# A change to a kernel

A Trainium2 kernel in raw Bass. Each change is traced through the code before it is run; then its result is given, and at the end why.

## The inputs

The reference program's inputs, by name, type and shape:

~~~text
x: float32 [16, 128, 128]
ctx_1024: float32 [16, 128, 128]
fside_Bx16xSxS2_0: float32 [16, 16, 128, 128]
L0_xattn_Wq: float32 [128, 128]
L0_xattn_bq: float32 [128]
L0_xattn_Wk: float32 [128, 128]
L0_xattn_bk: float32 [128]
L0_xattn_Wv: float32 [128, 128]
L0_xattn_bv: float32 [128]
L0_xattn_Wo: float32 [128, 128]
L0_xattn_bo: float32 [128]
L0_ffn_ln1_g: float32 [128]
L0_ffn_ln1_b: float32 [128]
L0_ffn_ln2_g: float32 [128]
L0_ffn_ln2_b: float32 [128]
L0_ffn_wq: float32 [128, 128]
L0_ffn_bq: float32 [128]
L0_ffn_wk: float32 [128, 128]
L0_ffn_bk: float32 [128]
L0_ffn_wv: float32 [128, 128]
L0_ffn_bv: float32 [128]
L0_ffn_wo: float32 [128, 128]
L0_ffn_bo: float32 [128]
L0_ffn_gate_w: float32 [128, 8]
L0_ffn_gate_b: float32 [8]
L0_ffn_w1: float32 [8, 128, 512]
L0_ffn_b1: float32 [8, 512]
L0_ffn_w2: float32 [8, 512, 128]
L0_ffn_b2: float32 [8, 128]
~~~

## The kernel

This version passes the check below. Parts that the changes do not touch are left out, as marked.

~~~python
import numpy as np
from contextlib import ExitStack
import concourse.bass as bass
from concourse import mybir
B, S, D = 16, 128, 128
NH, HD = 16, 8
E, F = 8, 512
FC = F // 128
EPS = 1e-5
SCALE = HD ** -0.5
G = 4
NG = NH // G
PAIR = 2 * S
NPAIR = B // 2
UNROLL = 4
NT = 3
ROWS = NT * NT * HD
KROWS = 96
VC = 32
# ... lines 20 to 25 stand in the diff
    if not isinstance(value, int) or value > 0:
        eng.wait_ge(sem, value)
        if apart is not None and not isinstance(value, int):
            eng.sem_inc(apart, 1)
class Step:
    def __init__(self, eng, layer, t):
        fixed = isinstance(t, int)
        snap = (lambda v: v) if fixed else eng.snap
        self.layer, self.t = layer, t
# ... lines 35 to 39 left out
    def group(self, k, g):
        return self.groups + (B * NG * self.layer + k * NG + g)
    def maxuse(self, k, g):
        return self.maxes + (B * PERM_M * (self.layer - 1) + k * PERM_M + g)
    def pair(self, j):
        return self.t * 2 + (NPAIR * self.layer + j)
# ... lines 46 to 52 stand in the diff
        def sb(name, shape, dt=f32):
            return ctx.enter_context(nc.sbuf_tensor(name, shape, dt))
        def sem(name):
            return ctx.enter_context(nc.semaphore(name))
        x_sb = sb("x_sb", [128, B, D])
        y_sb = sb("y_sb", [128, B, D])
        xn = sb("xn", [128, 2, 2, D])
# ... lines 60 to 63 left out
        ctx_in = sb("ctx_in", [128, 2, 2, D])
        hT = sb("hT", [128, 2, 2, PAIR])
        qk = sb("qk", [128, 2, PAIR])
        rest = sb("rest", [128, 2, PAIR])
        parts = sb("parts", [128, 2, NT, 2, PAIR], bf16)
# ... lines 69 to 74 stand in the diff
        maxT = sb("maxT", [128, 2, 128], bf16)
        outT = sb("outT", [128, 2, NG * S])
        rowsum_inv = sb("rowsum_inv", [128, NH])
        att = sb("att", [128, D])
        attT = sb("attT", [128, S])
# ... lines 80 to 89 left out
        cols = sb("cols", [128, 8])
        xbq_scaled = sb("xbq_scaled", [128, 1])
        rows = sb("rows", [128, 4, D])
        gate_w = sb("gate_w", [128, E])
# ... lines 94 to 102 stand in the diff
        is_best = sb("is_best", [128, B, E])
        expert_no = sb("expert_no", [128, E])
# ... lines 105 to 111 stand in the diff
        mbk = [ctx.enter_context(nc.psum_tensor(f"max_bank{i}", [128, G * S], f32)) for i in range(2)]
# ... lines 113 to 118 stand in the diff
        s_x = sem("x_loaded")
        s_w = sem("weights_loaded")
        s_moe = sem("expert_weights_loaded")
# ... lines 122 to 125 left out
        s_out = sem("out_stored")
        s_pool_const = sem("pool_constants")
# ... lines 128 to 133 left out
        s_xn = sem("xn_ready")
        s_t = sem("transposed")
        s_hT = sem("hT_ready")
        s_qkp = sem("qk_products")
        s_qk = sem("qk_ready")
        s_hi = sem("high_parts")
        s_r1 = sem("first_rest")
        s_mid = sem("middle_parts")
        s_lo = sem("low_parts")
        s_resbias = sem("residual_biased")
        s_vp = sem("v_products")
# ... lines 145 to 148 left out
        s_mparts = sem("max_parts")
        s_e = sem("scores_ready")
# ... lines 151 to 157 left out
        s_atr = sem("attention_transposed")
        s_attT = sem("attT_ready")
        s_oproj = sem("out_projected")
# ... lines 161 to 174 stand in the diff
                st = Step(eng, layer, t)
                for k in range(UNROLL):
                    slot(st, k, last)
# ... lines 178 to 183 stand in the diff
            sp.dma_start(x_sb[:, 0:4, :], xr[:, 0:4, :]).then_inc(s_x, 16)
            sp.dma_start(x_sb[:, 4:B, :], xr[:, 4:B, :]).then_inc(s_x, 16)
            for k in wx:
                sp.dma_start(wx[k][:], a["w_" + k]).then_inc(s_w, 16)
            sp.dma_start(wxo[:].rearrange("p d n -> p (d n)"),
                         bass.AP(tensor=a["w_xo"].tensor, offset=a["w_xo"].offset,
                                 ap=[[0, TQ], [HD * D, TR], [1, HD * D]])).then_inc(s_w, 16)
            sp.dma_start(cols[:], a["cols"]).then_inc(s_w, 16)
# ... lines 192 to 222 left out
            def load_ctx(first, i, pair_no):
                wait(sp, s_t, pair_no - 1)
                sp.dma_start(ctx_in[:, i, :, :],
                             a["ctx"][bass.ds(first, 2)].rearrange("b s d -> s b d")).then_inc(s_ctx[i], 16)
            sp.wait_ge(s_dve_const, 1)
            for layer in (SELF, CROSS, FFN):
                z = Step(sp, layer, 0)
                if layer == CROSS:
                    for n in range(3):
                        load_bias(n, z.batch(n), n, 0)
                    for j in range(2):
                        load_ctx(2 * j, j, z.pair(j))
# ... lines 235 to 242 stand in the diff
                def slot(st, k, last):
                    j = k // 2
                    if layer == CROSS and not (last and k >= 1):
                        load_bias(st.first + (k + 3), st.batch(k + 3), (k + 3) % 4, 0)
                    if k % 2 == 0:
                        if not (last and j == 1):
                            read_stack(layer, st.turn(j + 1), (j + 1) % 2, st.pair(j + 1))
                        if not last:
                            if layer == CROSS:
# ... lines 252 to 262 stand in the diff
            nc.gpsimd.memset(minus_half[:], -0.5).then_inc(s_pool_const, 1)
            nc.gpsimd.memset(causal[:], 0.0).then_inc(s_pool_const, 1)
            nc.gpsimd.memset(pick[:], 0.0).then_inc(s_pool_const, 1)
            nc.gpsimd.memset(in_block[:], 1.0).then_inc(s_pool_const, 1)
            pool.wait_ge(s_pool_const, 5)
            nc.gpsimd.affine_select(out=ident[:], in_=ident[:], compare_op=ALU.not_equal, fill=1.0, base=0,
                                    pattern=[[-1, 128]], channel_multiplier=1).then_inc(s_pool_const, 1)
            nc.gpsimd.affine_select(out=causal[:], in_=causal[:], compare_op=ALU.is_ge, fill=MASKED, base=0,
                                    pattern=[[1, S]], channel_multiplier=-1).then_inc(s_pool_const, 1)
            nc.gpsimd.affine_select(out=pick[:], in_=pick[:], compare_op=ALU.not_equal, fill=1.0, base=0,
                                    pattern=[[-1, NH], [0, S]], channel_multiplier=1).then_inc(s_pool_const, 1)
            nc.gpsimd.affine_select(out=in_block[:], in_=in_block[:], compare_op=ALU.is_ge, fill=0.0, base=0,
                                    pattern=[[-TR, TQ]], channel_multiplier=1).then_inc(s_pool_const, 1)
            pool.wait_ge(s_pool_const, 9)
            nc.gpsimd.affine_select(out=in_block[:], in_=in_block[:], compare_op=ALU.is_ge, fill=0.0, base=TR - 1,
                                    pattern=[[TR, TQ]], channel_multiplier=-1).then_inc(s_pool_const, 1)
            nc.gpsimd.affine_select(out=pick[:], in_=pick[:], compare_op=ALU.not_equal, fill=1.0, base=-NH,
# ... lines 280 to 285 stand in the diff
                nc.gpsimd.tensor_scalar(vareps[:], meanvar[:, :, 1], EPS, None, ALU.add).then_inc(s_ve, 1)
                wait(pool, s_ve, norm_no + 1)
                nc.gpsimd.tensor_tensor(rstd[:], vareps[:], minus_half[:], ALU.pow).then_inc(s_rstd, 1)
            def norm_no(st, j):
                return st.pair(j) if st.layer < FFN else (st.t * 4 + (2 * NPAIR + 2 * j))
            def start_pair(st, j):
# ... lines 292 to 294 left out
                if st.layer != SELF:
# ... lines 296 to 298 left out
                    for s in range(2):
                        r = res[:, st.first + (2 * j + s), :]
                        last = nc.gpsimd.tensor_tensor(r, r, row, ALU.add)
# ... lines 302 to 315 left out
            for layer in (SELF, CROSS, FFN):
# ... lines 317 to 323 left out
                def slot(st, k, last):
# ... lines 325 to 327 left out
                    if k % 2 == 1:
                        if layer == SELF and not (last and j == 1):
                            self_values(st, j + 1)
# ... lines 331 to 341 stand in the diff
                return nc.tensor.matmul(o, lhsT, rhs, start=start, stop=stop, **kw)
            def tr(o, src, stop=True):
                return nc.tensor.matmul(o, src, ident[:], start=True, stop=stop, is_transpose=True)
            def transposes(st, j):
                i = j % 2
                wait(pe, s_xn, st.pair(j) * 2 + 2)
                if st.layer == SELF:
                    wait(pe, s_r1, st.pair(j))
# ... lines 350 to 357 left out
            def qk_products(st, j):
                i, key_side = j % 2, 1 if st.layer == CROSS else 0
                wq, wk = ("xq", "xk") if st.layer == CROSS else ("fq", "fk")
                wait(pe, s_hT, st.pair(j) + 1 - NPAIR)
                mm(pb[:, 0:PAIR], wx[wq][:], hT[:, i, 0, :])
                mm(pb[:, PAIR:2 * PAIR], wx[wk][:], hT[:, i, key_side, :]).then_inc(s_qkp, 1)
            def v_products(st, j):
                i, key_side = j % 2, 1 if st.layer == CROSS else 0
                wv = wx["xv" if st.layer == CROSS else "fv"]
                for s in range(2):
                    last = mm(pb[:, s * S:(s + 1) * S], hT[:, i, key_side, s * S:(s + 1) * S], wv[:])
                last.then_inc(s_vp, 1)
            def score_maxes(st, k, g):
                wait(pe, s_mfree, st.maxuse(k, g) + (1 - 2 + MFREE_CREDIT))
                if g == 0:
                    wait(pe, s_stack[k // 2 % 2], st.turn(k // 2) * READS + READS)
                i, s, bank = k // 2 % 2, k % 2, mbk[(k * PERM_M + g) % 2]
                for h in range(G):
                    last = mm(bank[:, h * S:(h + 1) * S],
                              stack[:, i, 0, g * G + h, s * S:(s + 1) * S], stack[:, i, 1, g * G + h, s * S:(s + 1) * S])
                last.then_inc(s_mp, 1)
            def max_transposed(st, k):
                wait(pe, s_mparts, st.batch(k) + (1 - B))
                wait(pe, s_mfree, st.maxuse(k, NG) + (1 - 2 + MFREE_CREDIT))
                bank = mbk[(k * PERM_M + NG) % 2]
                nc.tensor.transpose(bank[:].bitcast(bf16)[:, 0:128], maxparts[:], identb[:]).then_inc(s_mp, 1)
# ... lines 384 to 419 left out
            def attention_transposed(st, k):
                wait(pe, s_att, st.batch(k) + 1)
                tr(fb[:, 0:S], att[:]).then_inc(s_atr, 1)
            def out_projected(st, k):
# ... lines 424 to 429 left out
                else:
                    wait(pe, s_attT, st.batch(k) + (1 - 2 * B))
# ... lines 432 to 438 stand in the diff
            for layer in (SELF, CROSS, FFN):
                z = Step(pe, layer, 0)
                full = layer != SELF
                for j in range(2):
                    if layer == CROSS and j == 0:
                        pe.wait_ge(s_r1, NPAIR)
                    if layer == FFN and j == 0:
                        pe.wait_ge(s_v, 2 * B)
# ... lines 447 to 449 left out
                    if full:
                        qk_products(z, j)
                        wait(pe, s_qk, z.pair(j) + 1 - NPAIR)
                    if full and j == 0:
                        v_products(z, 0)
                if full:
# ... lines 456 to 530 stand in the diff
                i = j % 2
                wait(act, s_t, st.pair(j) + 1)
                wait(act, s_vp, st.pair(j) - NPAIR - 1)
                if st.layer == CROSS:
                    nc.scalar.copy(hT[:, i, :, :].rearrange("p a k -> p (a k)"), pb[:]).then_inc(s_hT, 1)
                else:
                    nc.scalar.activation(hT[:, i, 0, :], pb[:, 0:PAIR], ACT.Identity,
                                         bias=cols[:, 5:6], scale=cols[:, 4:5]).then_inc(s_hT, 1)
# ... lines 539 to 558 left out
            def middle_parts(st, j):
                i, n = j % 2, 1 if st.layer == SELF else 2
                wait(act, s_r1, st.pair(j) + 1)
                nc.scalar.copy(parts[:, i, 1, 0:n, :], rest[:, 0:n, :]).then_inc(s_mid, 1)
            def exponentials(st, k, g):
                wait(act, s_e, st.group(k, g) + 1)
                wait(act, s_pv, st.group(k, g) + (1 - 4 + PV_CREDIT))
                nc.scalar.activation(probs[:, g, :], sbk[g % 2][:], ACT.Exp,
                                     scale=1.0 if st.layer == CROSS else SCALE).then_inc(s_p, 1)
            def take_out(st, k):
                wait(act, s_pv, st.group(k, NG) + PV_CREDIT)
                wait(act, s_otr, st.batch(k) + (1 - 2 + OTR_CREDIT))
                nc.scalar.copy(outT[:, k % 2, :], obk[k % 2][:]).then_inc(s_oevac, 1)
            def take_attT(st, k):
                wait(act, s_atr, st.batch(k) + (1 - 2 * B))
# ... lines 574 to 579 stand in the diff
                full = layer != SELF
                for j in range(2):
                    if full:
                        take_hT(z, j)
# ... lines 584 to 628 stand in the diff
            nc.vector.memset(vaug[:], 0.0).then_inc(s_chain, 1)
# ... lines 630 to 643 stand in the diff
            def row_stats(src, no):
                wait(dve, s_rstd, no, s_apart_dve)
                for s in range(2):
                    last = nc.vector.bn_stats(stats[:, s, :], src(s))
                last.then_inc(s_stats, 1)
                wait(dve, s_stats, no + 1, s_apart_dve)
                for s in range(2):
                    nc.vector.bn_aggr(meanvar[:, s, :], stats[:, s, :]).then_inc(s_mv, 1)
            def normalise(dst, src, no, sem_done):
                wait(dve, s_mv, no * 2 + 2)
                wait(dve, s_rstd, no + 1)
                for s in range(2):
                    nc.vector.tensor_scalar(dst(s), src(s), meanvar[:, s, 0:1], rstd[:, s:s + 1],
                                            ALU.subtract, ALU.mult).then_inc(sem_done, 1)
# ... lines 658 to 661 left out
            def xn_rows(j):
                return lambda s: xn[:, j % 2, s, :]
# ... lines 664 to 687 left out
            def take_values(st, j):
                wait(dve, s_vp, st.pair(j) + 1 - NPAIR)
                wait(dve, s_pv, (st.pair(j) * 2 - 2) * NG + PV_CREDIT)
                row = rows[:, 0 if st.layer == CROSS else 2, :]
                for s in range(2):
                    nc.vector.tensor_tensor(vaug[:, (2 * j + s) % UNROLL, :, 0:HD],
                                            pb[:, s * S:(s + 1) * S].rearrange("p (h d) -> p h d", d=HD),
                                            row.rearrange("p (h d) -> p h d", d=HD), ALU.add).then_inc(s_v, 1)
# ... lines 696 to 710 left out
            def max_parts(st, k):
                wait(dve, s_mfree, st.maxuse(k, NG) + MFREE_CREDIT)
                nc.vector.tensor_scalar(maxparts[:, 0:NH], rowmax[:], -1.0, None, ALU.mult).then_inc(s_mhi, 1)
                wait(dve, s_mhi, st.batch(k) + (1 - B))
                nc.vector.scalar_tensor_tensor(out=maxparts[:, NH:2 * NH], in0=rowmax[:], scalar=-1.0,
                                               in1=maxparts[:, 0:NH], op0=ALU.mult,
                                               op1=ALU.subtract).then_inc(s_mparts, 1)
# ... lines 718 to 750 left out
            for layer in (SELF, CROSS, FFN):
# ... lines 752 to 755 left out
                for j in range(2):
# ... lines 757 to 760 left out
                    if full and j == 0:
                        take_values(z, 0)
                if full:
                    for g in range(NG):
# ... lines 765 to 834 stand in the diff
    g = {k: np.ascontiguousarray(v) for k, v in inputs.items()}
    x_ = lambda n: g["L0_xattn_" + n]
    f_ = lambda n: g["L0_ffn_" + n]
    arrays = {
        "x": g["x"], "ctx": g["ctx_1024"], "bias": g["fside_Bx16xSxS2_0"],
        "w_xq": x_("Wq").T, "w_xk": x_("Wk").T, "w_xv": x_("Wv").T, "w_xo": x_("Wo").T,
        "w_fq": f_("wq"), "w_fk": f_("wk"), "w_fv": f_("wv"), "w_fo": f_("wo"),
        "cols": np.stack([x_("bq"), x_("bk"), f_("bq"), f_("bk"), f_("ln1_g"), f_("ln1_b"),
# ... lines 843 to 849 stand in the diff
    aps = {k: nc.dram_tensor("in_" + k, v.shape, mybir.dt.from_np(v.dtype), kind="ExternalInput").ap()
           for k, v in arrays.items()}
    out = nc.dram_tensor("out", (B, S, D), mybir.dt.float32, kind="ExternalOutput").ap()
# ... lines 853 to 855 left out
~~~

## The check

Each version is built for the chip and then run in the instruction-level simulator with its race detector on. The run must end, and the outputs must be finite and agree with the reference within bounds. A version can fail by a data race, a semaphore race, a deadlock, NaN or inf, wrong values, a read of memory that it has not written, or a refusal by the build. The simulator fills memory that was never written with NaN and refuses most reads of bytes that still belong to an earlier tile.

## Change 1, to the kernel above

~~~diff
--- before.py
+++ after.py
@@ -20,6 +20,10 @@
 MASKED = -1e30
 TR = D // HD
 TQ = S // TR
+TILE = 128
+NTILES = B * S // TILE + E - 1
+TBUF = 4
+WIDTH = 2 * D + 1
 SELF, CROSS, FFN = 0, 1, 2
 PERM_M = NG + 1
 def wait(eng, sem, value, apart=None):
@@ -46,7 +50,7 @@
     def turn(self, j):
         return self.t + (NPAIR // 2 * self.layer + j // 2)
 def build(nc, a, out):
-    f32, bf16 = mybir.dt.float32, mybir.dt.bfloat16
+    f32, bf16, i32 = mybir.dt.float32, mybir.dt.bfloat16, mybir.dt.int32
     ALU, ACT, AX = mybir.AluOpType, mybir.ActivationFunctionType, mybir.AxisListType
     ctx = ExitStack()
     with ctx:
@@ -69,6 +73,7 @@
         stack = sb("stack", [KROWS, 2, 2, NH, PAIR], bf16)
         vaug = sb("vaug", [128, UNROLL, NH, VC])
         bias_in = sb("bias_in", [128, 4, NH, S])
+        rows_out = bias_in[:].rearrange("p a h k -> p (a h k)")[:, 0:B * WIDTH].rearrange("p (b w) -> p b w", w=WIDTH)
         probs = sb("probs", [128, NG, G * S])
         rowmax = sb("rowmax", [128, NH])
         maxparts = sb("maxparts", [128, 128], bf16)
@@ -94,9 +99,8 @@
         gate_b = sb("gate_b", [128, E])
         w1 = sb("w1", [128, E, F])
         w2 = sb("w2", [128, E, FC, D])
-        b1 = sb("b1", [128, E, FC])
-        b2 = sb("b2", [1, E, D])
-        ones_row = sb("ones_row", [1, S])
+        b1_rows = sb("b1_rows", [128, E, F])
+        b2_rows = sb("b2_rows", [128, E, D])
         hn2T = sb("hn2T", [128, B * S])
         logits = sb("logits", [128, B, E])
         best = sb("best", [128, B])
@@ -105,7 +109,23 @@
         place = sb("place", [128, B, E])
         first_best = sb("first_best", [128, B])
         onehot = sb("onehot", [128, B, E])
-        mid = sb("mid", [128, 2, FC, S])
+        before = sb("before", [128, 128])
+        ones = sb("ones", [128, 128])
+        prefix = sb("prefix", [128, 2, B // 2 + B, E])
+        tile_ends = sb("tile_ends", [128, B])
+        over_end = sb("over_end", [128, E, B])
+        starts = sb("starts", [128, 2, E // 2 + E])
+        place_in = sb("place_in", [128, B, E])
+        position = sb("position", [128, B])
+        position_i = sb("position_i", [128, B], i32)
+        tile_no = sb("tile_no", [128, NTILES])
+        started = sb("started", [1, NTILES, E])
+        tile_expert = sb("tile_expert", [1, NTILES])
+        tile_expert_i = sb("tile_expert_i", [1, NTILES], i32)
+        filler = sb("filler", [128, WIDTH])
+        tile_in = vaug[:].rearrange("p b h c -> p (b h c)")[:, 0:TBUF * WIDTH].rearrange("p (b w) -> p b w", w=WIDTH)
+        hn2T_tile, moe = xn[:, 0, :, :], xn[:, 1, :, :]
+        mid, midT = probs[:, 0:2, :], probs[:, 2:4, :]
         pb = ctx.enter_context(nc.psum_tensor("prep_bank", [128, 512], f32))
         fb = ctx.enter_context(nc.psum_tensor("finish_bank", [128, 512], f32))
         sbk = [ctx.enter_context(nc.psum_tensor(f"score_bank{i}", [128, G * S], f32)) for i in range(2)]
@@ -113,6 +133,7 @@
         obk = [ctx.enter_context(nc.psum_tensor(f"out_bank{i}", [128, NG * S], f32)) for i in range(2)]
         scratch = nc.dram_tensor("parts_scratch", (2, 2, NT, HD, NH, PAIR), bf16, kind="Internal").ap()
         row_elems = NH * PAIR
+        routed = nc.dram_tensor("routed_rows", (NTILES * TILE, WIDTH), f32, kind="Internal").ap()
         WRITES, READS = 2 * NT * 16, (NT + 1) * 16
         s_apart_dve = sem("waited_apart_dve")
         s_apart_pool = sem("waited_apart_pool")
@@ -161,14 +182,26 @@
         s_res = sem("residual_done")
         s_g = sem("gate_products")
         s_hn2 = sem("hn2T_ready")
-        s_rr = sem("residuals_summed")
+        s_copied = sem("rows_copied")
+        s_rr = sem("rows_summed")
         s_chain = sem("gate_chain")
+        s_rank = sem("rank_products")
+        s_route = sem("positions_ready")
+        s_fill = sem("filler_written")
+        s_routed = sem("rows_routed")
+        s_tile = [sem(f"tile_loaded{i}") for i in range(TBUF)]
+        s_stored = [sem(f"tile_stored{i}") for i in range(TBUF)]
+        s_xT = sem("tile_transposed")
+        s_tT = sem("hn2T_tile_ready")
         s_up = sem("hidden_products")
-        s_mid2 = sem("hidden_ready")
+        s_mid2 = sem("hidden_biased")
+        s_midp = sem("hidden_transposed")
+        s_midT = sem("midT_ready")
         s_dn = sem("expert_output")
-        s_acc = sem("expert_added")
+        s_moe_out = sem("moe_ready")
+        s_sum = sem("tile_summed")
         P_CREDIT, PV_CREDIT, OEV_CREDIT, OTR_CREDIT, RES_CREDIT, MFREE_CREDIT = 2, 4, 2, 2, 1, 2
-        DN_CREDIT, ACC_CREDIT = 2, 2
+        SUM_CREDIT, COPY_CREDIT = 1, 1
         block = ctx.enter_context(nc.Block())
         def steps(eng, layer, slot):
             def body(t, last):
@@ -178,6 +211,15 @@
             with eng.Fori(0, B // UNROLL - 1) as t:
                 body(t, False)
             body(B // UNROLL - 1, True)
+        def tile_slots(eng, slot):
+            slot(0, 0)
+            with eng.Fori(0, (NTILES - 3) // TBUF) as t:
+                for k in range(1, TBUF + 1):
+                    slot(eng.snap(t * TBUF + k), k)
+            for s in range(NTILES - 2, NTILES + 1):
+                slot(s, s)
+        def due(s, k, ahead):
+            return 0 <= s + ahead < NTILES if isinstance(s, int) else True
         @block.sync
         def _(sp):
             xr = a["x"].rearrange("b s d -> s b d")
@@ -235,8 +277,11 @@
                 if layer == SELF:
                     sp.dma_start(w1[:], a["w1"].rearrange("e h f -> h e f")).then_inc(s_moe, 16)
                     sp.dma_start(w2[:], a["w2"].rearrange("e (c p) h -> p e c h", p=128)).then_inc(s_moe, 16)
-                    sp.dma_start(b1[:], a["b1"]).then_inc(s_moe, 16)
-                    sp.dma_start(b2[:], a["b2"]).then_inc(s_moe, 16)
+                    sp.dma_start(b1_rows[:], a["b1"].partition_broadcast(128)).then_inc(s_moe, 16)
+                    sp.dma_start(b2_rows[:], a["b2"].partition_broadcast(128)).then_inc(s_moe, 16)
+                    sp.wait_ge(s_pool_const, 18)
+                    sp.dma_start(routed.rearrange("(t p) w -> p t w", p=TILE),
+                                 filler[:].unsqueeze(1).to_broadcast([128, NTILES, WIDTH])).then_inc(s_fill, 16)
                 write_parts(layer, z.turn(0), 0, z.pair(0))
                 read_stack(layer, z.turn(0), 0, z.pair(0))
                 write_parts(layer, z.turn(1), 1, z.pair(1))
@@ -252,11 +297,17 @@
                                 load_ctx(st.first + 2 * (j + 2), j, st.pair(j + 2))
                             write_parts(layer, st.turn(j + 2), j, st.pair(j + 2))
                 steps(sp, layer, slot)
-            outr = out.rearrange("b s d -> s b d")
-            with sp.Fori(0, B // 2) as t:
-                sp.wait_ge(s_acc, t * (2 * E) + (2 * E + ACC_CREDIT))
-                sp.dma_start(outr[:, bass.ds(t * 2, 2), :], x_sb[:, bass.ds(t * 2, 2), :]).then_inc(s_out, 16)
-            sp.wait_ge(s_out, 16 * (B // 2))
+            sp.wait_ge(s_routed, 16 * B)
+            def load_tile(i, buf):
+                wait(sp, s_stored[buf], (i - buf) * (16 // TBUF))
+                sp.dma_start(tile_in[:, buf, :], routed[bass.ds(i * TILE, TILE), :]).then_inc(s_tile[buf], 16)
+            for i in range(TBUF - 1):
+                load_tile(i, i)
+            with sp.Fori(0, (NTILES - TBUF + 1) // TBUF) as t:
+                for k in range(TBUF):
+                    load_tile(sp.snap(t * TBUF + (TBUF - 1 + k)), (TBUF - 1 + k) % TBUF)
+            for i in range(TBUF):
+                sp.wait_ge(s_stored[i], 16 * ((NTILES - 1 - i) // TBUF + 1))
         @block.gpsimd
         def _(pool):
             nc.gpsimd.memset(ident[:], 0.0).then_inc(s_pool_const, 1)
@@ -280,6 +331,17 @@
                                     pattern=[[-1, NH], [0, S]], channel_multiplier=1).then_inc(s_pool_const, 1)
             nc.gpsimd.iota(expert_no[:], pattern=[[1, E]], base=0, channel_multiplier=0,
                            allow_small_or_imprecise_dtypes=True).then_inc(s_pool_const, 1)
+            nc.gpsimd.memset(before[:], 1.0).then_inc(s_pool_const, 1)
+            nc.gpsimd.memset(filler[:], 0.0).then_inc(s_pool_const, 1)
+            nc.gpsimd.iota(tile_ends[:], pattern=[[TILE, B]], base=0, channel_multiplier=0,
+                           allow_small_or_imprecise_dtypes=True).then_inc(s_pool_const, 1)
+            nc.gpsimd.iota(tile_no[:], pattern=[[1, NTILES]], base=0, channel_multiplier=0,
+                           allow_small_or_imprecise_dtypes=True).then_inc(s_pool_const, 1)
+            pool.wait_ge(s_pool_const, 16)
+            nc.gpsimd.affine_select(out=before[:], in_=before[:], compare_op=ALU.is_gt, fill=0.0, base=0,
+                                    pattern=[[1, 128]], channel_multiplier=-1).then_inc(s_pool_const, 1)
+            nc.gpsimd.iota(filler[:].bitcast(i32)[:, 2 * D:WIDTH], pattern=[[0, 1]], base=B * S,
+                           channel_multiplier=1).then_inc(s_pool_const, 1)
             pool.wait_ge(s_w, 16 * 15)
             def inverse_deviation(norm_no):
                 wait(pool, s_mv, norm_no * 2 + 2, s_apart_pool)
@@ -331,11 +393,33 @@
                         if not last:
                             low_parts(st, j + 2)
                 steps(pool, layer, slot)
+            pool.wait_ge(s_e, 2 * B * NG)
+            nc.gpsimd.iota(rows_out.bitcast(i32)[:, :, 2 * D], pattern=[[S, B]], base=0,
+                           channel_multiplier=1).then_inc(s_rr, 1)
             with pool.Fori(0, NPAIR) as t:
                 inverse_deviation(t + 4 * NPAIR)
-                pool.wait_ge(s_hn2, t + 1)
-                last = nc.gpsimd.tensor_tensor(x_sb[:, bass.ds(t * 2, 2), :], x_sb[:, bass.ds(t * 2, 2), :],
-                                               y_sb[:, bass.ds(t * 2, 2), :], ALU.add).then_inc(s_rr, 1)
+                nc.gpsimd.tensor_tensor(rows_out[:, bass.ds(t * 2, 2), D:2 * D], x_sb[:, bass.ds(t * 2, 2), :],
+                                        y_sb[:, bass.ds(t * 2, 2), :], ALU.add).then_inc(s_rr, 1)
+            pool.wait_ge(s_fill, 16)
+            pool.wait_ge(s_rr, NPAIR + 1)
+            pool.wait_ge(s_copied, NPAIR + COPY_CREDIT)
+            pool.wait_ge(s_route, 1)
+            for n in range(B):
+                nc.gpsimd.indirect_dma_start(
+                    out=routed, out_offset=bass.IndirectOffsetOnAxis(ap=position_i[:, n:n + 1], axis=0),
+                    in_=rows_out[:, n, :], in_offset=None).then_inc(s_routed, 16)
+            def store_tile(i, buf):
+                wait(pool, s_sum, i + (1 + SUM_CREDIT), s_apart_pool)
+                nc.gpsimd.indirect_dma_start(
+                    out=out.rearrange("b s d -> (b s) d"),
+                    out_offset=bass.IndirectOffsetOnAxis(ap=tile_in[:, buf, :].bitcast(i32)[:, 2 * D:WIDTH], axis=0),
+                    in_=tile_in[:, buf, D:2 * D], in_offset=None,
+                    bounds_check=B * S - 1, oob_is_err=False).then_inc(s_stored[buf], 16)
+            with pool.Fori(0, NTILES // TBUF) as t:
+                for k in range(TBUF):
+                    store_tile(t * TBUF + k, k)
+            for i in range(NTILES // TBUF * TBUF, NTILES):
+                store_tile(i, i % TBUF)
         @block.tensor
         def _(pe):
             def mm(o, lhsT, rhs, start=True, stop=True, **kw):
@@ -432,7 +516,6 @@
                     mm(fb[:, 0:D], attT[:], wx["fo"][:]).then_inc(s_oproj, 1)
             pe.sem_inc(s_pv, PV_CREDIT)
             pe.sem_inc(s_otr, OTR_CREDIT)
-            pe.sem_inc(s_dn, DN_CREDIT)
             pe.wait_ge(s_pool_const, 12)
             pe.wait_ge(s_dve_const, 4)
             pe.wait_ge(s_w, 16 * 15)
@@ -456,75 +539,101 @@
                     for g in range(NG):
                         score_maxes(z, 0, g)
                     max_transposed(z, 0)
-                for g in range(NG // 2):
-                    scores(z, 0, g)
-                    if full:
-                        score_maxes(z, 1, g)
                 def slot(st, k, last):
                     j = k // 2
-                    more = not (last and k >= UNROLL - 1)
-                    more2 = not (last and k >= UNROLL - 2)
+                    more = not (last and k == UNROLL - 1)
                     next_pair = k % 2 == 1 and not (last and j == 1)
                     pair_after = k % 2 == 0 and not last
-                    for g in range(NG // 2, NG):
-                        add_outputs(st, k, g - 2)
-                        scores(st, k, g)
-                        if full and more:
-                            score_maxes(st, k + 1, g)
+                    scores(st, k, 0)
+                    if full and more:
+                        score_maxes(st, k + 1, 0)
+                    scores(st, k, 1)
+                    if full and more:
+                        score_maxes(st, k + 1, 1)
+                    add_outputs(st, k, 0)
+                    scores(st, k, 2)
+                    if full and more:
+                        score_maxes(st, k + 1, 2)
+                    add_outputs(st, k, 1)
+                    if full and next_pair:
+                        wait(pe, s_qk, st.pair(j + (1 if last else 2)) + (1 - NPAIR))
+                        v_products(st, j + 1)
+                    scores(st, k, 3)
+                    if full and more:
+                        score_maxes(st, k + 1, 3)
                     add_outputs(st, k, 2)
                     if pair_after:
                         if full:
                             wait(pe, s_v, st.batch(2 * (j + 1)))
                         transposes(st, j + 2)
-                    if more:
-                        if full:
-                            max_transposed(st, k + 1)
-                        scores(st, k + 1, 0)
                     add_outputs(st, k, 3)
-                    if full and more2:
-                        score_maxes(st, k + 2, 0)
-                    if more:
-                        scores(st, k + 1, 1)
+                    if full and more:
+                        max_transposed(st, k + 1)
                     out_transposed(st, k)
-                    if full and more2:
-                        score_maxes(st, k + 2, 1)
-                    if full and pair_after:
-                        qk_products(st, j + 2)
-                    if full and next_pair:
-                        wait(pe, s_qk, st.pair(j + (1 if last else 2)) + (1 - NPAIR))
-                        v_products(st, j + 1)
-                    if layer == FFN:
-                        attention_transposed(st, k)
                     if full:
+                        if layer == FFN:
+                            attention_transposed(st, k)
+                        if pair_after:
+                            qk_products(st, j + 2)
                         out_projected(st, k)
                 steps(pe, layer, slot)
             pe.wait_ge(s_v, 3 * B)
             pe.wait_ge(s_res, 3 * B + RES_CREDIT)
-            with pe.Fori(0, NPAIR) as t:
-                pe.wait_ge(s_xn, t * 2 + (3 * B + 2))
-                for s in range(2):
-                    last = tr(pb[:, s * S:(s + 1) * S], xn[:, 0, s, :])
-                last.then_inc(s_t, 1)
-                pe.wait_ge(s_hn2, t + 1)
+            with pe.Fori(0, NPAIR // 2) as t:
+                for i in range(2):
+                    pe.wait_ge(s_xn, t * 4 + (3 * B + 2 + 2 * i))
+                    pe.wait_ge(s_hn2, t * 2 + i)
+                    for s in range(2):
+                        last = tr(pb[:, s * S:(s + 1) * S], xn[:, i, s, :])
+                    last.then_inc(s_t, 1)
+            pe.wait_ge(s_hn2, NPAIR)
             for n in range(B):
                 last = mm(fb[:, n * E:(n + 1) * E], hn2T[:, n * S:(n + 1) * S], gate_w[:])
             last.then_inc(s_g, 1)
+            pe.wait_ge(s_chain, 9)
+            mm(fb[:, 0:B * E], before[:], onehot[:].rearrange("p b e -> p (b e)"))
+            mm(fb[:, B * E:2 * B * E], ones[:], onehot[:].rearrange("p b e -> p (b e)")).then_inc(s_rank, 1)
+            def expert(i):
+                return pe.value_load(tile_expert_i[0:1, i:i + 1] if isinstance(i, int)
+                                     else tile_expert_i[0:1, bass.ds(i, 1)], min_val=0, max_val=E - 1)
+            def tile_transposed(i, k):
+                wait(pe, s_tile[k % TBUF], (i - k % TBUF) * (16 // TBUF) + 16)
+                wait(pe, s_tT, i - 1)
+                tr(pb[:, k % 2 * S:(k % 2 + 1) * S], tile_in[:, k % TBUF, 0:D]).then_inc(s_xT, 1)
+            def hidden(i, k):
+                e = expert(i)
+                wait(pe, s_tT, i + 1)
+                wait(pe, s_mid2, i - 1)
+                mm(sbk[k % 2][:], hn2T_tile[:, k % 2, :], w1[:, bass.ds(e, 1), :].rearrange("p o f -> p (o f)")).then_inc(s_up, 1)
+            def hidden_transposed(i, k):
+                wait(pe, s_mid2, i + 1)
+                wait(pe, s_midT, i - 1)
+                for c in range(FC):
+                    last = tr(mbk[k % 2][:, c * S:(c + 1) * S], mid[:, k % 2, c * 128:(c + 1) * 128])
+                last.then_inc(s_midp, 1)
+            def expert_output(i, k):
+                e = expert(i)
+                wait(pe, s_midT, i + 1)
+                wait(pe, s_moe_out, i + (SUM_CREDIT - 1))
+                for c in range(FC):
+                    last = mm(obk[k % 2][:, 0:D], midT[:, k % 2, c * S:(c + 1) * S],
+                              w2[:, bass.ds(e, 1), c, :].rearrange("p o d -> p (o d)"), start=c == 0, stop=c == FC - 1)
+                last.then_inc(s_dn, 1)
             pe.wait_ge(s_moe, 64)
-            with pe.Fori(0, B) as n:
-                hn = hn2T[:, bass.ds(n * S, S)]
-                def hidden(e):
-                    for c in range(FC):
-                        last = mm(sbk[e % 2][:, c * S:(c + 1) * S], w1[:, e, c * 128:(c + 1) * 128], hn)
-                    last.then_inc(s_up, 1)
-                hidden(0)
-                for e in range(E):
-                    if e + 1 < E:
-                        hidden(e + 1)
-                    pe.wait_ge(s_mid2, n * E + (e + 1))
-                    pe.wait_ge(s_acc, n * E + (e + 1 - 2 + ACC_CREDIT))
-                    for c in range(FC):
-                        mm(obk[e % 2][:, 0:D], mid[:, e % 2, c, :], w2[:, e, c, :], start=c == 0, stop=False)
-                    mm(obk[e % 2][:, 0:D], ones_row[:], b2[:, e, :], start=False).then_inc(s_dn, 1)
+            pe.wait_ge(s_route, 1)
+            tile_transposed(0, 0)
+            tile_transposed(1, 1)
+            hidden(0, 0)
+            def expert_slot(s, k):
+                if due(s, k, 1):
+                    hidden(s + 1, k + 1)
+                if due(s, k, 0):
+                    hidden_transposed(s, k)
+                if due(s, k, 2):
+                    tile_transposed(s + 2, k + 2)
+                if due(s, k, -1):
+                    expert_output(s - 1, k - 1)
+            tile_slots(pe, expert_slot)
         @block.scalar
         def _(act):
             def take_hT(st, j):
@@ -574,6 +683,7 @@
                 nc.scalar.copy(attT[:], fb[:, 0:S]).then_inc(s_attT, 1)
             act.sem_inc(s_p, P_CREDIT)
             act.sem_inc(s_oevac, OEV_CREDIT)
+            act.sem_inc(s_copied, COPY_CREDIT)
             act.wait_ge(s_dve_const, 5)
             for layer in (SELF, CROSS, FFN):
                 z = Step(act, layer, 0)
@@ -584,45 +694,53 @@
                         take_qk(z, j)
                     high_parts(z, j, z.turn(j) * WRITES)
                     middle_parts(z, j)
-                for g in range(NG // 2):
-                    exponentials(z, 0, g)
                 def slot(st, k, last):
                     j = k // 2
-                    more = not (last and k >= UNROLL - 1)
                     pair_after = k % 2 == 0 and not last
-                    parts_due = k % 2 == 1 and not last
+                    exponentials(st, k, 0)
+                    exponentials(st, k, 1)
+                    if k % 2 == 1 and not last:
+                        middle_parts(st, j + 2)
                     exponentials(st, k, 2)
-                    if parts_due and full:
-                        take_qk(st, j + 2)
                     exponentials(st, k, 3)
                     if pair_after and full:
                         take_hT(st, j + 2)
-                    if parts_due and full:
-                        high_parts(st, j + 2, st.turn(j + 2) * WRITES)
                     if pair_after and not full:
                         high_parts(st, j + 2, st.turn(j + 2) * WRITES)
-                    if more:
-                        exponentials(st, k + 1, 0)
                     take_out(st, k)
-                    if more:
-                        exponentials(st, k + 1, 1)
-                    if parts_due:
-                        middle_parts(st, j + 2)
                     if layer == FFN:
                         take_attT(st, k)
+                    if full:
+                        if pair_after:
+                            take_qk(st, j + 2)
+                            high_parts(st, j + 2, st.turn(j + 2) * WRITES)
                 steps(act, layer, slot)
-            with act.Fori(0, NPAIR) as t:
-                act.wait_ge(s_t, t + (3 * NPAIR + 1))
-                nc.scalar.activation(hn2T[:, bass.ds(t * PAIR, PAIR)], pb[:, 0:PAIR], ACT.Identity,
-                                     bias=cols[:, 7:8], scale=cols[:, 6:7]).then_inc(s_hn2, 1)
-            with act.Fori(0, B) as n:
-                for e in range(E):
-                    act.wait_ge(s_up, n * E + (e + 1))
-                    act.wait_ge(s_dn, n * E + (e + 1 - 2 + DN_CREDIT))
-                    for c in range(FC):
-                        last = nc.scalar.activation(mid[:, e % 2, c, :], sbk[e % 2][:, c * S:(c + 1) * S], ACT.Relu,
-                                                    bias=b1[:, e, c:c + 1], scale=1.0)
-                    last.then_inc(s_mid2, 1)
+            act.wait_ge(s_e, 2 * B * NG)
+            with act.Fori(0, NPAIR // 2) as t:
+                for i in range(2):
+                    n = act.snap(t * 2 + i)
+                    act.wait_ge(s_xn, n * 2 + (3 * B + 2))
+                    nc.scalar.copy(rows_out[:, bass.ds(n * 2, 2), 0:D], xn[:, i, :, :]).then_inc(s_copied, 1)
+                    act.wait_ge(s_t, n + (3 * NPAIR + 1))
+                    nc.scalar.activation(hn2T[:, bass.ds(n * PAIR, PAIR)], pb[:, 0:PAIR], ACT.Identity,
+                                         bias=cols[:, 7:8], scale=cols[:, 6:7]).then_inc(s_hn2, 1)
+            def take_tile(i, k):
+                act.wait_ge(s_xT, i + 1)
+                wait(act, s_up, i - 1)
+                nc.scalar.activation(hn2T_tile[:, k % 2, :], pb[:, k % 2 * S:(k % 2 + 1) * S], ACT.Identity,
+                                     bias=cols[:, 7:8], scale=cols[:, 6:7]).then_inc(s_tT, 1)
+            def rectify(i, k):
+                act.wait_ge(s_midp, i + 1)
+                wait(act, s_dn, i - 1)
+                nc.scalar.activation(midT[:, k % 2, :], mbk[k % 2][:], ACT.Relu).then_inc(s_midT, 1)
+            take_tile(0, 0)
+            take_tile(1, 1)
+            def expert_slot(s, k):
+                if due(s, k, 0):
+                    rectify(s, k)
+                if due(s, k, 2):
+                    take_tile(s + 2, k + 2)
+            tile_slots(act, expert_slot)
         @block.vector
         def _(dve):
             nc.vector.memset(stack[64:KROWS, :, :, :, :], 0.0).then_inc(s_dve_const, 1)
@@ -630,14 +748,17 @@
             dve.wait_ge(s_chain, 1)
             nc.vector.memset(vaug[:, :, :, HD:HD + 1], 1.0).then_inc(s_dve_const, 1)
             nc.vector.memset(maxparts[:], 0.0).then_inc(s_dve_const, 1)
-            nc.vector.memset(ones_row[:], 1.0).then_inc(s_chain, 1)
+            nc.vector.memset(ones[:], 1.0).then_inc(s_chain, 1)
+            nc.vector.memset(prefix[:], 0.0).then_inc(s_chain, 1)
+            nc.vector.memset(starts[:], 0.0).then_inc(s_chain, 1)
             dve.wait_ge(s_pool_const, 6)
             nc.vector.tensor_copy(identb[:], ident[:]).then_inc(s_dve_const, 1)
             dve.wait_ge(s_w, 16 * 15)
             nc.vector.tensor_scalar(xbq_scaled[:], cols[:, 0:1], SCALE, None, ALU.mult).then_inc(s_dve_const, 1)
             dve.sem_inc(s_res, RES_CREDIT)
             dve.sem_inc(s_mfree, MFREE_CREDIT)
-            dve.sem_inc(s_acc, ACC_CREDIT)
+            dve.sem_inc(s_moe_out, SUM_CREDIT)
+            dve.sem_inc(s_sum, SUM_CREDIT)
             dve.wait_ge(s_x, 32)
             def norm_no(st, j):
                 return st.pair(j) if st.layer < FFN else (st.t * 4 + (2 * NPAIR + 2 * j))
@@ -765,70 +886,123 @@
                         row_maxes(z, 0, g)
                     max_parts(z, 0)
                     take_maxT(z, 0)
-                    for g in range(NG // 2):
-                        row_maxes(z, 1, g)
                 def slot(st, k, last):
                     j = k // 2
-                    more = not (last and k >= UNROLL - 1)
-                    more2 = not (last and k >= UNROLL - 2)
+                    more = not (last and k == UNROLL - 1)
                     next_pair = k % 2 == 1 and not (last and j == 1)
                     pair_after = k % 2 == 0 and not last
                     rest_due = k % 2 == 1 and not last
+                    if full and more:
+                        row_maxes(st, k + 1, 0)
+                    if rest_due:
+                        first_rest(st, j + 2)
                     if pair_after:
                         norm_stats(st, j + 2)
                     if full and more:
-                        row_maxes(st, k + 1, 2)
+                        row_maxes(st, k + 1, 1)
                     if pair_after:
                         norm_between(st, j + 2)
                     if full and more:
-                        row_maxes(st, k + 1, 3)
-                        max_parts(st, k + 1)
+                        row_maxes(st, k + 1, 2)
+                    if full and next_pair:
+                        take_values(st, j + 1)
                     if pair_after:
                         norm_rows(st, j + 2)
                     if full and more:
+                        row_maxes(st, k + 1, 3)
+                        max_parts(st, k + 1)
                         take_maxT(st, k + 1)
-                    if rest_due:
-                        first_rest(st, j + 2)
-                    if full and more2:
-                        row_maxes(st, k + 2, 0)
                     attention(st, k)
-                    if full and more2:
-                        row_maxes(st, k + 2, 1)
-                    if full and next_pair:
-                        take_values(st, j + 1)
                     if full:
                         residual(st, k)
                 steps(dve, layer, slot)
             dve.wait_ge(s_res, 3 * B + RES_CREDIT)
-            with dve.Fori(0, NPAIR) as t:
-                rows_of = lambda s: y_sb[:, t * 2 + s, :]
-                row_stats(rows_of, t + 4 * NPAIR)
-                dve.wait_ge(s_t, t + 3 * NPAIR)
-                normalise(lambda s: xn[:, 0, s, :], rows_of, t + 4 * NPAIR, s_xn)
-            chain = [2]
+            with dve.Fori(0, NPAIR // 2) as t:
+                for i in range(2):
+                    n = dve.snap(t * 2 + i)
+                    rows_of = lambda s: y_sb[:, n * 2 + s, :]
+                    row_stats(rows_of, n + 4 * NPAIR)
+                    dve.wait_ge(s_t, n + (3 * NPAIR - 1))
+                    dve.wait_ge(s_copied, n + (COPY_CREDIT - 1))
+                    normalise(xn_rows(i), rows_of, n + 4 * NPAIR, s_xn)
+            chain = [4]
             def link(ins):
                 chain[0] += 1
                 ins.then_inc(s_chain, 1)
                 dve.wait_ge(s_chain, chain[0])
+            over_b = lambda t: t.unsqueeze(1).to_broadcast([128, B, E])
+            over_e = lambda t: t.unsqueeze(2).to_broadcast([128, B, E])
             dve.wait_ge(s_g, 1)
-            over_b = lambda t: t[:].unsqueeze(1).to_broadcast([128, B, E])
-            over_e = lambda t: t[:].unsqueeze(2).to_broadcast([128, B, E])
             link(nc.vector.tensor_tensor(logits[:], fb[:, 0:B * E].rearrange("p (b e) -> p b e", e=E),
-                                         over_b(gate_b), ALU.add))
+                                         over_b(gate_b[:]), ALU.add))
             link(nc.vector.tensor_reduce(best[:], logits[:], AX.X, ALU.max))
-            link(nc.vector.tensor_tensor(is_best[:], logits[:], over_e(best), ALU.is_equal))
-            link(nc.vector.tensor_scalar(is_best[:], is_best[:], -float(E), float(E), ALU.mult, ALU.add))
-            link(nc.vector.tensor_tensor(place[:], is_best[:], over_b(expert_no), ALU.add))
+            link(nc.vector.tensor_tensor(is_best[:], logits[:], over_e(best[:]), ALU.is_equal))
+            link(nc.vector.scalar_tensor_tensor(out=place[:], in0=is_best[:], scalar=-float(E), in1=over_b(expert_no[:]),
+                                                op0=ALU.mult, op1=ALU.add))
             link(nc.vector.tensor_reduce(first_best[:], place[:], AX.X, ALU.min))
-            link(nc.vector.tensor_tensor(onehot[:], over_b(expert_no), over_e(first_best), ALU.is_equal))
-            dve.wait_ge(s_rr, NPAIR)
-            with dve.Fori(0, B) as n:
-                r = x_sb[:, n, :]
-                for e in range(E):
-                    dve.wait_ge(s_dn, n * E + (e + 1 + DN_CREDIT))
-                    dve.wait_ge(s_acc, n * E + (e + ACC_CREDIT))
-                    nc.vector.scalar_tensor_tensor(out=r, in0=obk[e % 2][:, 0:D], scalar=onehot[:, n, e:e + 1],
-                                                   in1=r, op0=ALU.mult, op1=ALU.add).then_inc(s_acc, 1)
+            chain_onehot = nc.vector.scalar_tensor_tensor(
+                out=onehot[:], in0=over_e(first_best[:]), scalar=float(E), in1=over_b(expert_no[:]),
+                op0=ALU.add, op1=ALU.is_equal)
+            link(chain_onehot)
+            dve.wait_ge(s_rank, 1)
+            half_b, half_e = B // 2, E // 2
+            link(nc.vector.tensor_copy(prefix[:, 0, half_b:, :],
+                                       fb[:, B * E:2 * B * E].rearrange("p (b e) -> p b e", e=E)))
+            i, step = 0, 1
+            while step < B:
+                link(nc.vector.tensor_tensor(prefix[:, 1 - i, half_b:, :], prefix[:, i, half_b:, :],
+                                             prefix[:, i, half_b - step:half_b - step + B, :], ALU.add))
+                i, step = 1 - i, step * 2
+            link(nc.vector.tensor_tensor(over_end[:], prefix[:, i, half_b + B - 1, :].unsqueeze(2).to_broadcast([128, E, B]),
+                                         tile_ends[:].unsqueeze(1).to_broadcast([128, E, B]), ALU.is_gt))
+            link(nc.vector.tensor_reduce(starts[:, 0, half_e:], over_end[:], AX.X, ALU.add))
+            j, step = 0, 1
+            while step < E:
+                link(nc.vector.tensor_tensor(starts[:, 1 - j, half_e:], starts[:, j, half_e:],
+                                             starts[:, j, half_e - step:half_e - step + E], ALU.add))
+                j, step = 1 - j, step * 2
+            start = starts[:, j, half_e - 1:half_e - 1 + E]
+            link(nc.vector.tensor_tensor(place_in[:], fb[:, 0:B * E].rearrange("p (b e) -> p b e", e=E),
+                                         prefix[:, i, half_b - 1:half_b - 1 + B, :], ALU.add))
+            link(nc.vector.scalar_tensor_tensor(out=place[:], in0=over_b(start), scalar=float(TILE), in1=place_in[:],
+                                                op0=ALU.mult, op1=ALU.add))
+            link(nc.vector.tensor_tensor(place_in[:], place[:], onehot[:], ALU.mult))
+            link(nc.vector.tensor_reduce(position[:], place_in[:], AX.X, ALU.add))
+            link(nc.vector.tensor_copy(position_i[:], position[:]))
+            link(nc.vector.tensor_tensor(started[:], tile_no[0:1, :].unsqueeze(2).to_broadcast([1, NTILES, E]),
+                                         starts[0:1, j, half_e - 1:half_e - 1 + E].unsqueeze(1).to_broadcast([1, NTILES, E]),
+                                         ALU.is_ge))
+            link(nc.vector.tensor_reduce(tile_expert[:], started[:], AX.X, ALU.add))
+            nc.vector.tensor_scalar(tile_expert_i[:], tile_expert[:], -1.0, None, ALU.add).then_inc(s_route, 1)
+            dve.wait_ge(s_route, 1)
+            dve.wait_ge(s_moe, 64)
+            def expert(i):
+                return dve.value_load(tile_expert_i[0:1, i:i + 1] if isinstance(i, int)
+                                      else tile_expert_i[0:1, bass.ds(i, 1)], min_val=0, max_val=E - 1)
+            def hidden_biased(i, k):
+                e = expert(i)
+                dve.wait_ge(s_up, i + 1)
+                wait(dve, s_midp, i - 1)
+                nc.vector.tensor_tensor(mid[:, k % 2, :], sbk[k % 2][:],
+                                        b1_rows[:, bass.ds(e, 1), :].rearrange("p o f -> p (o f)"),
+                                        ALU.add).then_inc(s_mid2, 1)
+            def tile_summed(i, k):
+                e = expert(i)
+                dve.wait_ge(s_dn, i + 1)
+                wait(dve, s_sum, i + (SUM_CREDIT - 1))
+                nc.vector.tensor_tensor(moe[:, k % 2, :], obk[k % 2][:, 0:D],
+                                        b2_rows[:, bass.ds(e, 1), :].rearrange("p o d -> p (o d)"),
+                                        ALU.add).then_inc(s_moe_out, 1)
+                dve.wait_ge(s_moe_out, i + (1 + SUM_CREDIT))
+                r = tile_in[:, k % TBUF, D:2 * D]
+                nc.vector.tensor_tensor(r, r, moe[:, k % 2, :], ALU.add).then_inc(s_sum, 1)
+            hidden_biased(0, 0)
+            def expert_slot(s, k):
+                if due(s, k, 1):
+                    hidden_biased(s + 1, k + 1)
+                if due(s, k, -1):
+                    tile_summed(s - 1, k - 1)
+            tile_slots(dve, expert_slot)
 def kernel(**inputs):
     import concourse.bacc as bacc
     from concourse.bass_utils import run_bass_kernel_spmd
@@ -843,7 +1017,7 @@
                           f_("ln2_g"), f_("ln2_b")], axis=1),
         "xbv": x_("bv"), "xbo": x_("bo"), "fbv": f_("bv"), "fbo": f_("bo"),
         "gate_w": f_("gate_w"), "gate_b": f_("gate_b"), "w1": f_("w1"), "w2": f_("w2"),
-        "b1": f_("b1").reshape(E, FC, 128).transpose(2, 0, 1), "b2": f_("b2").reshape(1, E, D),
+        "b1": f_("b1"), "b2": f_("b2"),
     }
     arrays = {k: np.ascontiguousarray(v) for k, v in arrays.items()}
     nc = bacc.Bacc("TRN2", target_bir_lowering=False, num_devices=1)
~~~

### Trace

1. The hunks in order.
 - Constants: NTILES = 16 + 8 - 1 = 23, TBUF = 4, WIDTH = 257; `i32` added.
 - Buffers: `rows_out` views bias_in, `tile_in` views vaug, `hn2T_tile`/`moe` view xn, `mid`/`midT` view probs. b1, b2, ones_row and the old mid go; b1_rows, b2_rows and the ranking buffers come; DRAM `routed` is new.
 - Semaphores: s_acc goes; s_copied, s_rank, s_route, s_fill, s_routed, s_tile, s_stored and the tile pipeline's set come.
 - SP: filler store, then tile loads. Pool: constants, row sums, scatters.
 - PE, ACT, DVE: attention slots reordered, double-buffered final norm, ranking chain, tile loop on sbk, mbk, obk and pb.
 - Host: b1 and b2 in plain layout.

2. View sizes. rows_out uses 16*257 = 4112 of bias_in's 4*16*128 = 8192 words. tile_in uses 4*257 = 1028 of vaug's 2048. mid and midT each take two of the four 512-word probs groups. All fit.

3. SBUF space. Additions: 16384 + 4096 + 512 + 512 + 1536 + 64 + 512 + 96 + 512 + 64 + 64 + 92 + 736 + 92 + 92 + 1028 = 26392 B. Removals: 128 + 4096 + 512 + 4096 = 8832 B. Net growth is 17560 B. Several allocations (lines 60 to 63, 80 to 89) are left out, so the total cannot be formed. The printed buffers with the additions come to about 195,000 B; the unseen weights and constants decide the rest against the roughly 208 KiB of the Trainium skill's SBUF page. No overflow is shown.

4. Pool constants. Five memsets and four selects give 9; the in_block select, pick select and expert_no iota give 12. The four new instructions give 16, matching `pool.wait_ge(s_pool_const, 16)`. The `before` select and filler iota give 18, matching SP's wait of 18. PE's wait of 12 still covers what it covered.

5. Reordered attention slots: can they cycle? PE slot k runs scores(k,0), score_maxes(k+1,0), and so on, up to max_transposed(k+1), out_transposed(k). DVE runs row_maxes(k+1,0..3), max_parts, take_maxT, then attention(k).
 - max_transposed(k+1) needs max_parts(k+1), which needs score_maxes already issued. attention(k) comes after take_maxT on DVE, and out_transposed comes after max_transposed on PE: consistent.
 - Even slot: norm_rows(j+2) on DVE precedes row_maxes(k+1,3); PE transposes(j+2) follows score_maxes(k+1,3). ACT take_hT(j+2) waits for s_t, then take_out for add_outputs(k,3), in PE's order. qk_products(j+2) then feeds take_qk at ACT's slot end.
 - Odd slot: v_products(j+1) waits for that take_qk, finished in the even slot; take_values(j+1) asks s_pv for batches below 2j only.
 No cycle appears in the printed waits; the bodies of scores and add_outputs are left out.

6. Final norm. For pair n, DVE waits s_t >= n + 23 and s_copied >= n, with one credit, so copies of pairs up to n-2 are done before xn[:, n%2] is rewritten. At n = 1, s_t >= 24 covers the last FFN pair. At n = 7 it asks 30, that is six tail transposes: pairs 0 to 5. PE asks s_xn >= 48 + 2n + 2 and s_hn2 >= n. These agree.

7. rows_out against bias_in. Pool and ACT each wait s_e >= 2*16*4 = 128, the end of CROSS scores; FFN loads no bias. Pool's rows cover columns 128..255 and 256, ACT's 0..127: disjoint. s_rr reaches 1 + 8 = 9 and s_copied 8 + 1 = 9, the values Pool asks before scattering.

8. The chain counts. Increments of s_chain: `nc.vector.memset(vaug[:], 0.0)` makes 1, ones 2, prefix 3, starts 4. So `chain = [4]` is right for `link`, whose waits then are: logits 5, best 6, is_best 7, place 8, first_best 9, onehot 10. In the old code vaug and ones_row gave 2, agreeing with `chain = [2]`; so no unseen increment is needed to explain that count.

9. PE's consumer is
 `pe.wait_ge(s_chain, 9)`
 `mm(fb[:, 0:B * E], before[:], onehot[:]...)`.
 Does 9 cover onehot? Value 9 is the completion of the reduce into first_best. The instruction that writes onehot, `chain_onehot`, is issued by DVE only after its own `dve.wait_ge(s_chain, 9)`, and its increment makes 10. So the same value 9 releases both the DVE write of onehot and the PE read of it.

10. Is another order present? PE's previous waits are s_hn2 >= 8, and DVE's s_g wait concerns the gate products that PE made earlier; neither places onehot before PE. No `wait` stands inside `mm`. After the matmuls, s_rank makes DVE wait for PE, the opposite direction. The overview of the Trainium skill says that engines run in parallel and synchronise only through semaphores. So PE reads onehot in SBUF while DVE may still be writing it: an unordered read and write on every schedule. onehot has no earlier writer, so the bytes may also be the NaN fill.

11. fb itself: PE overwrites the logits' bank after s_chain >= 9, past the logits read at 5, so that access is ordered. `ones` is written by count 2 and `before` by 17 of s_pool_const. PE's explicit wait on that semaphore is only 12, but SP's filler DMA waits for 18; does that reach PE? PE's `pe.wait_ge(s_moe, 64)` comes after the rank matmuls. Another path exists: Pool's program order puts the select before the inverse_deviation increments, which DVE awaits through s_rstd and PE through s_xn. `before` is therefore ordered.

12. Tile loop. s = 0, then 1..20, then 21, 22, 23; `due` stops transposes past tile 22, and dynamic s = 20 reaches tile 22 exactly. SP loads 0..2, then 5*4 = 20 more: 3..22. For load 4, buffer 0, s_stored >= 4*4 = 16: one store. For load 22, buffer 2, (22-2)*4 = 80: five stores. Final waits are 96, 96, 96, 80, summing to 23 stores.

13. Tile hand-offs. tile_transposed(i) waits s_tT >= i-1, so its pb half is free; hidden(i) waits s_mid2 >= i-1 for the sbk bank; hidden_transposed waits s_midT; expert_output waits s_moe_out >= i with one credit, so i-1 outputs were taken. At i = 0 the old users of these banks ended with s_res and s_route. pb halves share one bank between PE and ACT: while ACT's take_tile(i) reads half i%2, PE's transpose of tile i+1 waits only s_tT >= i, so same-bank overlap is possible at take_tile(0)/tile_transposed(1). By the PSUM page's collision rule that is a second suspect, also of the data-race kind, if the detector compares banks rather than addresses.

14. Weighing. The certain fault is the wait of 9 where onehot completes at 10: released by the same value as its writer, with no other ordering. It is met before the routing and the tile loop. The pb overlap comes later. A read of the unwritten onehot would be a consequence of the same missing order. The forecast is that the race detector reports the PE read of onehot against the DVE write.

Verdict before the run: it fails with a data race (chance of passing: 4 in 100).

### Result

The version failed with a data race.

~~~text
RaceCondition: Single-core race (core 0)
READ(onehot) without proper synchronization with prior op WRITE(onehot) which is DVE instruction #1143, but this READ is only synchronized with DVE instructions through #1142.
Prior Instruction I-6533 : DVE TensorScalarPtr wait:S[gate_chain]>=9 out=[dt.float32@onehot_set:[[128, 128], [1, 128]]] in=[dt.float32@first_best_set:[[16, 128], [1, 16], [0, 8]], 8, dt.float32@expert_no_set:[[8, 128], [0, 16], [1, 8]]] op0=AluOpType.add reverse0=False op1=AluOpType.is_equal reverse1=False apply_transpose=False is_tensor_scalar_addr=False is_scalar_tensor_tensor=True is_tensor_tensor_scan=False negate_second_output=False  update:S[gate_chain]++1
Current Instruction I-3783 :  PE Matmult wait:S[gate_chain]>=9 out=[dt.float32@finish_bank_set:[[512, 128], [1, 128]]] in=[dt.float32@onehot_set:[[128, 128], [1, 128]], dt.float32@before_set:[[128, 128], [1, 128]]] start_tensor_calc=True stop_tensor_calc=True tile_size=(128, 128) tile_position=(0, 0) 
Prior Instruction Traceback:
  File 
~~~

## Trying a fix

Step 9 found this fault: DVE instruction #1143, I-6533, writes `onehot` after waiting for `gate_chain` 9 and brings it to 10, while PE matmul I-3783 waits for the same 9 and is ordered only through #1142. The PE wait has to count 10.

~~~diff
--- before.py
+++ after.py
@@ -591,5 +591,5 @@
                 last = mm(fb[:, n * E:(n + 1) * E], hn2T[:, n * S:(n + 1) * S], gate_w[:])
             last.then_inc(s_g, 1)
-            pe.wait_ge(s_chain, 9)
+            pe.wait_ge(s_chain, 10)
             mm(fb[:, 0:B * E], before[:], onehot[:].rearrange("p b e -> p (b e)"))
             mm(fb[:, B * E:2 * B * E], ones[:], onehot[:].rearrange("p b e -> p (b e)")).then_inc(s_rank, 1)
~~~

With 10, both rank matmuls follow the completed `onehot` write. No deadlock arises: `link(chain_onehot)` supplies the tenth increment before DVE waits for `s_rank`, and the eleventh comes only after PE signals it. No space changes. The routing and tile loop, not yet reached, may hide a second fault; the shared `pb` bank of step 14 is the main doubt, though its halves are disjoint. The printed hand-off counts agree, so passing is likelier. Chance of passing: 77 in 100.

The patched version failed with a data race.

~~~text
PsumBankConflict: PSUM bank conflict (core 0): Activation READ(prep_bank) and the earlier PE WRITE(prep_bank) both use PSUM bank 0, partitions 0-31, and nothing orders them: the earlier instruction is PE instruction #3620 and engine Activation is only synchronized with PE instructions through #3619. Two engines may not access one 2048-byte PSUM bank within the same 32-partition quadrant at the same time, reads included and whether or not their bytes overlap (here partitions 0-127 on PE and 0-127 on Activation): the bank is one single-ported RAM per partition and the hardware does not arbitrate. On trn2 the NEFF runs to completion and NRT reports TRAINIUM_NC_ERROR_TYPE_PSUM_COLLISION (NRT_EXEC_COMPLETED_WITH_ERR, code 1004), a colliding read can return corrupted data and a colliding Activation or DVE write is mostly dropped; measured for every pairing of a PE write, an Activation read or write and a DVE read or write in one block, clean across quadrants and across banks. Order the two with a semaphore wait, or put them on different banks. (neuron-cc's scheduler fences such pairs, in a
~~~

### A second try, on top of the first

The first fault is gone: the run passes `onehot`, and a second fault it hid, the suspect of step 14, shows. ACT reads `prep_bank`, ordered through PE #3619, beside PE write #3620. The text is cut before any traceback, so these are likely `take_tile(0, 0)` and `tile_transposed(1, 1)`. ACT waits `s_xT` 1, one transpose; tile 1's transpose waits `s_tT` 0, which holds nothing. Disjoint halves of `pb` still share one bank. The change's half-bank pair, by `k % 2`, set it off; later tiles repeat it. Consecutive tiles need separate banks or a stricter wait. `fb` is idle: DVE's last read of it precedes `s_route`, which PE awaits before `tile_transposed(0, 0)`. Alternating `pb` and `fb` keeps the change's double buffering; `sbk`, `mbk` and `obk` already alternate whole banks.

~~~diff
--- before.py
+++ after.py
@@ -600,5 +600,5 @@
                 wait(pe, s_tile[k % TBUF], (i - k % TBUF) * (16 // TBUF) + 16)
                 wait(pe, s_tT, i - 1)
-                tr(pb[:, k % 2 * S:(k % 2 + 1) * S], tile_in[:, k % TBUF, 0:D]).then_inc(s_xT, 1)
+                tr((pb, fb)[k % 2][:, 0:S], tile_in[:, k % TBUF, 0:D]).then_inc(s_xT, 1)
             def hidden(i, k):
                 e = expert(i)
@@ -728,5 +728,5 @@
                 act.wait_ge(s_xT, i + 1)
                 wait(act, s_up, i - 1)
-                nc.scalar.activation(hn2T_tile[:, k % 2, :], pb[:, k % 2 * S:(k % 2 + 1) * S], ACT.Identity,
+                nc.scalar.activation(hn2T_tile[:, k % 2, :], (pb, fb)[k % 2][:, 0:S], ACT.Identity,
                                      bias=cols[:, 7:8], scale=cols[:, 6:7]).then_inc(s_tT, 1)
             def rectify(i, k):
~~~

Tile i and tile i+1 now use different banks. Tile i+2 returns to tile i's bank only after `s_tT` reaches i+1, so `take_tile(i)` has finished; ACT's read waits for `s_xT` i+1. No count or allocation changes, and `fb`'s earlier readers end before `s_route`. The remaining risk is a later fault in the stores or tile hand-offs, which the stop concealed; their printed counts agree, so a pass is likely. Chance of passing: 83 in 100.

The patched version passed the check.

The pass confirms both mends in the simulator; the patched version was not run on a chip. They cure both faults and give up no overlap. The second try's "later tiles repeat it" is false: from s = 0 on, `hidden(s + 1)` waits for `s_tT` s + 2 before `tile_transposed(s + 2)`. Only the opening pair lacked order. The second message is cut before it names a line, but the second patch changes only these two accesses, so the pass bears the place out. A wait for `s_tT` 1 before `tile_transposed(1, 1)` would order the pair too, but would give up its overlap.

## Why change 1 failed

A reader on another engine that nothing else orders must wait for at least the count its own writer makes; the code's `link` sequence decides which. Before the change only DVE used `onehot`, and `link` made DVE wait for it.

For PSUM the rule is the one on the Trainium skill's PSUM page: order engines by bank and quadrant, not by address. The old tail kept it, as PE waited for `s_hn2` before rewriting `pb`. In the change, `hidden(0, 0)`, which waits for `take_tile(0, 0)`, comes only after `tile_transposed(1, 1)`.

A chip could be harmed by the first fault too: with no semaphore to order the two engines, PE could count ranks from unwritten `onehot` bytes. No chip run shows it.

The trace in hindsight. The forecast was right; step 9 decided the first fault and step 10 found no other order.

Step 13 found the second fault, and the run answers its "if": the detector compares banks. Its general clause, "waits only s_tT >= i", is false for i >= 1: PE issues `hidden(i)` before `tile_transposed(i+1)`, and that waits s_tT >= i + 1. Its example, `take_tile(0)` against `tile_transposed(1)`, is the one open pair. The patched version lacks that overlap within a bank, since odd tiles use `fb`.

Step 11's conclusion for `before` holds; beside its path through Pool, SP waits for 18 before it issues the stack reads that PE awaits.

Steps 3 and 5 rested partly on left-out lines; the build and the passing run settle both for the simulator.

To carry over. When a consumer on another engine waits for a literal count on a semaphore that a chain of instructions increments, recount the chain from its starting value and check that the literal is at least the count made by the instruction that writes the operand, unless something else orders the two. Where two engines use one PSUM bank in the same 32-partition quadrant, check that their accesses are ordered, the opening iterations included, even when their columns are disjoint.
